# A change to a kernel

A Trainium2 kernel in Tile for eight cores. Each change is traced through the code before it is run; then its result is given, and at the end why.

## The inputs

From the reference program:

~~~python
kernel_name = 'mk_audio_tower_d1_tok_audfeat2048_r4_d5baf7'
~~~

The reference program's inputs, by name, type and shape, before any split over the cores:

~~~text
x: bfloat16 [8, 750, 320]
L0_tok_ln_pre_g: bfloat16 [640]
L0_tok_ln_pre_b: bfloat16 [640]
L0_tok_router_w: bfloat16 [8, 640]
L0_tok_router_b: bfloat16 [8]
L0_tok_shared_w12: bfloat16 [256, 640]
L0_tok_shared_w3: bfloat16 [512, 128]
L0_tok_experts_w12: bfloat16 [8, 256, 640]
L0_tok_experts_w3: bfloat16 [8, 512, 128]
L0_tok_ln_post_g: bfloat16 [512]
L0_tok_ln_post_b: bfloat16 [512]
L0_attn_Wq: bfloat16 [2048, 512]
L0_attn_bq: bfloat16 [2048]
L0_attn_Wk: bfloat16 [512, 512]
L0_attn_bk: bfloat16 [512]
L0_attn_Wv: bfloat16 [512, 512]
L0_attn_bv: bfloat16 [512]
L0_attn_Wo: bfloat16 [512, 2048]
L0_ffn_gate_w: bfloat16 [8, 512]
L0_ffn_w_gate: bfloat16 [8, 512, 352]
L0_ffn_w_up: bfloat16 [8, 512, 352]
L0_ffn_w_down: bfloat16 [8, 352, 512]
L0_ffn_shgate_w: bfloat16 [512]
L0_ffn_shw_gate: bfloat16 [512, 704]
L0_ffn_shw_up: bfloat16 [512, 704]
L0_ffn_shw_down: bfloat16 [704, 512]
~~~

## The kernel

This version passes the check below. Lines that stand in the diff are not repeated here, as marked.

~~~python
# ... lines 1 to 4 stand in the diff
F32 = mybir.dt.float32
F16 = mybir.dt.float16
ACT = mybir.ActivationFunctionType
ALU = mybir.AluOpType
AX = mybir.AxisListType
T = 375
NT = [128, 128, 119]
E = 8
HF = 352
HS = 704
CAP = 128
NS = E * CAP
LIM = 128
def input_shard_spec():
    return {"x": (("core_a", "core_b", "hbm"), None, None)}
def kernel(tc, ins, outs):
    nc = tc.nc
    out = outs[0]
    x = ins["x"]
    with tc.sbuf_pool(name="w", bufs=1) as wp, tc.sbuf_pool(name="c", bufs=1) as cp, \
            tc.sbuf_pool(name="s", bufs=2) as sp, tc.psum_pool(name="ps", bufs=1) as psp, \
            tc.tile_pool(name="dram", bufs=1, space=bass.MemoryType.DRAM) as dp:
        def bank(tag, bufs, shape, dt):
            t = psp.tile([128, 512 if dt == F32 else 1024], dt, name=tag, tag=tag, bufs=bufs)
            f = 1
            for v in shape[1:]:
                f *= v
            t = t[0:shape[0], 0:f]
            return t.rearrange("p (a b) -> p a b", a=shape[1]) if len(shape) == 3 else t
        def mm(shape, dt=F32):
            return bank("mm", 4, shape, dt)
        def acct(shape, dt=F32):
            return bank("acc", 3, shape, dt)
        def sm(shape, dt=F32):
# ... lines 39 to 73 stand in the diff
        wvT = aw.tile([128, 4, 512], BF, name="wvT")
        wqT = aw.tile([128, 4, 2048], BF, name="wqT")
        woT = aw.tile([128, 16, 512], BF, name="woT")
        wgf = wp.tile([128, 4 * E * HF + 32], BF, name="wg")
        wuf = wp.tile([128, 4 * E * HF + 32], BF, name="wu")
        nc.vector.memset(wgf[:, 4 * E * HF:], 0.0)
        nc.vector.memset(wuf[:, 4 * E * HF:], 0.0)
        wg = wgf[:, 0:4 * E * HF].rearrange("p (k e h) -> p k e h", k=4, e=E)
        wu = wuf[:, 0:4 * E * HF].rearrange("p (k e h) -> p k e h", k=4, e=E)
        swg = wp.tile([128, 4, HS], BF, name="swg")
# ... lines 84 to 94 stand in the diff
        nc.sync.dma_start_transpose(out=wvT[:], in_=ins["L0_attn_Wv"][:, :])
        nc.sync.dma_start_transpose(out=wqT[:], in_=ins["L0_attn_Wq"][:, :])
        nc.sync.dma_start_transpose(out=woT[:], in_=ins["L0_attn_Wo"][:, :])
        nc.sync.dma_start(out=swg[:], in_=ins["L0_ffn_shw_gate"].rearrange("(k p) h -> p k h", p=128))
        nc.sync.dma_start(out=swu[:], in_=ins["L0_ffn_shw_up"].rearrange("(k p) h -> p k h", p=128))
        nc.sync.dma_start(out=swd[:, 0:5, :], in_=ins["L0_ffn_shw_down"][0:640, :].rearrange("(k p) h -> p k h", p=128))
        nc.sync.dma_start(out=swd[0:64, 5, :], in_=ins["L0_ffn_shw_down"][640:704, :])
        for k in range(4):
            nc.sync.dma_start(out=wg[:, k, :, :], in_=ins["L0_ffn_w_gate"][:, k * 128:(k + 1) * 128, :].rearrange("e p h -> p e h"))
            nc.sync.dma_start(out=wu[:, k, :, :], in_=ins["L0_ffn_w_up"][:, k * 128:(k + 1) * 128, :].rearrange("e p h -> p e h"))
        def stats(src_chunks, n, eps):
            st = sp.tile([128, len(src_chunks), 6], F32, name="st", bufs=3)
            for c, a in enumerate(src_chunks):
                nc.vector.bn_stats(out=st[:n, c, :], in_=a)
# ... lines 109 to 159 stand in the diff
        nc.scalar.copy(rwT[:], p[:])
        rgb = cp.tile([128, 2, 5, 8], F32, name="rgb")
        rg = cp.tile([128, 5, 32], BF, name="rg")
        for v in range(2):
            nc.gpsimd.tensor_tensor(out=rgb[:, v], in0=rwT[:], in1=colv[:, v * 5:v * 5 + 5].unsqueeze(2).to_broadcast([128, 5, 8]), op=ALU.mult)
            nc.gpsimd.tensor_copy(rg[:, :, v * 16:v * 16 + 8], rgb[:, v])
            nc.gpsimd.tensor_tensor(out=rg[:, :, v * 16 + 8:v * 16 + 16], in0=rgb[:, v], in1=rg[:, :, v * 16:v * 16 + 8], op=ALU.subtract)
        xT = tp.tile([128, 5, 384], BF, name="xT", tag="xa")
        for k in range(5):
            p = mm([128, 384], BF)
            for i in range(3):
                nc.tensor.transpose(p[:, i * 128:(i + 1) * 128], xt[:, i, k * 128:(k + 1) * 128], idb[:])
            nc.scalar.copy(xT[:, k, :], p[:])
        pr = sm([128, 4, 32])
# ... lines 174 to 183 stand in the diff
                nc.tensor.transpose(p[:, i * 128:(i + 1) * 128], n16[:, i, k * 128:(k + 1) * 128], idh[:])
            if k % 2 == 0:
                nc.scalar.activation(out=nxT[:, k, :], in_=p[:], func=ACT.Identity, scale=colv[:, k:k + 1], bias=colv[:, 5 + k:6 + k])
# ... lines 187 to 208 stand in the diff
        nc.scalar.activation(out=ex[:], in_=ex[:], func=ACT.Exp)
        nc.vector.tensor_tensor(out=mk[:], in0=lg[:], in1=mx[:, :, 1:2].to_broadcast([128, 3, 8]), op=ALU.is_ge)
        nc.vector.tensor_reduce(out=z[:], in_=ex[:], axis=AX.X, op=ALU.add)
        nc.vector.tensor_mul(ex[:], ex[:], mk[:])
# ... lines 213 to 219 stand in the diff
            g = mm([128, T])
            u = mm([128, T])
            for k in range(5):
# ... lines 223 to 241 stand in the diff
        va = cp.tile([128, 3, 4, 130], BF, name="va")
        nc.gpsimd.memset(va[:, :, :, 128:130], 1.0)
        h = cp.tile([128, 3, 512], F32, name="h", tag="hn")
        def w3_stage(i):
            n = NT[i]
            acc = acct([128, 512])
            for q, e in enumerate(order):
                nc.tensor.matmul(acc[:n, :], lhsT=actT[:, e, i * 128:i * 128 + n], rhs=w3T[:, 0, e * 512:(e + 1) * 512],
                                 start=q == 0, stop=q == 8)
            mv, rs = stats([acc[:n, :]], n, 1e-6)
            nc.vector.scalar_tensor_tensor(out=h[:n, i, :], in0=acc[:n, :], scalar=mv[:n, 0:1], in1=pg[:n, :],
                                           op0=ALU.subtract, op1=ALU.mult)
# ... lines 254 to 260 stand in the diff
            for k in range(4):
# ... lines 262 to 279 stand in the diff
            kv_stage(i)
        tp.release()
        wdp = tc.alloc_tile_pool(name="wdp", bufs=1)
        tp2 = tc.alloc_tile_pool(name="att", bufs=1)
        wd = wdp.tile([128, E, 3, 512], BF, name="wd")
        for j in range(2):
            nc.sync.dma_start(out=wd[:, :, j, :], in_=ins["L0_ffn_w_down"][:, j * 128:(j + 1) * 128, :].rearrange("e p h -> p e h"))
        nc.sync.dma_start(out=wd[0:96, :, 2, :], in_=ins["L0_ffn_w_down"][:, 256:352, :].rearrange("e p h -> p e h"))
        attT = tp2.tile([128, 16, 384], BF, name="attT")
        sqT = tp2.tile([128, 8, T], BF, name="sqT")
        kv = cp.tile([128, 4, 130], BF, name="kv")
        def kv_group(g):
            pkv = acct([128, 130])
            for i in range(3):
                n = NT[i]
                nc.tensor.matmul(pkv[:], lhsT=sk[:n, i, g * 128:(g + 1) * 128], rhs=va[:n, i, g, :], start=i == 0, stop=i == 2)
            nc.vector.tensor_copy(kv[:, g, :], pkv[:])
        def q_head(hh):
            pq = mm([128, T])
            for k in range(4):
                nc.tensor.matmul(pq[:], lhsT=wqT[:, k, hh * 128:(hh + 1) * 128], rhs=lT[:, k, 0:T], start=k == 0, stop=k == 3)
            eq = sp.tile([128, T], BF, name="eq")
            nc.scalar.activation(out=eq[:], in_=pq[:], func=ACT.Relu, scale=-1.0, bias=nbq[:, hh:hh + 1])
            nc.scalar.activation(out=eq[:], in_=eq[:], func=ACT.Exp, scale=-1.0)
            nc.vector.scalar_tensor_tensor(out=sqT[:, hh % 8, :], in0=pq[:], scalar=bq1[:, hh:hh + 1], in1=eq[:], op0=ALU.add, op1=ALU.max)
        def att_group(g, i):
            n = NT[i]
            pn = sm([128, 4])
            for j in range(4):
                hh = g * 4 + j
                nc.tensor.matmul(pn[:n, j:j + 1], lhsT=sqT[:, hh % 8, i * 128:i * 128 + n], rhs=kv[:, g, 128:129], start=True, stop=True)
            rn = sp.tile([128, 4], F32, name="rn", bufs=3)
            nc.vector.tensor_scalar_add(rn[:n], pn[:n], 1e-6)
            nc.vector.reciprocal(rn[:n], rn[:n])
            po = acct([128, 4, 128])
            for j in range(4):
                hh = g * 4 + j
                nc.tensor.matmul(po[:n, j, :], lhsT=sqT[:, hh % 8, i * 128:i * 128 + n], rhs=kv[:, g, 0:128], start=True, stop=True)
            if n < 128:
                at = tp2.tile([128, 512], BF, name="at2", bufs=2)
                nc.gpsimd.memset(at[96:128, :], 0.0)
            else:
                at = tp2.tile([128, 512], BF, name="at", bufs=3)
            nc.vector.tensor_mul(at[:n, :].rearrange("p (j e) -> p j e", j=4), po[:n],
                                 rn[:n].unsqueeze(2).to_broadcast([n, 4, 128]))
            nc.sync.dma_start_transpose(out=attT[:, g * 4:(g + 1) * 4, i * 128:(i + 1) * 128], in_=at[:])
        for g in range(4):
            q_head(g * 4)
            q_head(g * 4 + 1)
            if g == 0:
                for gg in range(4):
                    kv_group(gg)
            else:
                att_group(g - 1, 0)
            q_head(g * 4 + 2)
            if g > 0:
                att_group(g - 1, 1)
# ... lines 337 to 372 stand in the diff
            nc.vector.tensor_sub(l2lo[:n, :], l2n[:n, :], l2[:n, i, :])
            return l2lo
        def l2_stage(i, l2lo):
            n = NT[i]
            p = mm([128, 4, 128], F16)
            for k in range(4):
                nc.tensor.transpose(p[:, k, :], l2[:, i, k * 128:(k + 1) * 128], idh[:])
            nc.scalar.copy(l2T[:, :, i * 128:(i + 1) * 128], p[:])
            p = mm([128, 4, 128], F16)
            for k in range(4):
                nc.tensor.transpose(p[:, k, :], l2lo[:, k * 128:(k + 1) * 128], idh[:])
            loT = sp.tile([128, 4, 128], F16, name="loT", bufs=2)
            nc.vector.tensor_copy(loT[:], p[:])
            pl = sm([128, 9])
            for k in range(4):
# ... lines 388 to 431 stand in the diff
            g = mm([128, t1 - t0])
            u = mm([128, t1 - t0])
            for k in range(4):
                nc.tensor.matmul(g[:m], lhsT=swg[:, k, sl], rhs=l2T[:, k, t0:t1], start=k == 0, stop=k == 3)
            for k in range(4):
                nc.tensor.matmul(u[:m], lhsT=swu[:, k, sl], rhs=l2T[:, k, t0:t1], start=k == 0, stop=k == 3)
            s = sp.tile([128, 384], BF, name="s", bufs=3)
            nc.scalar.activation(out=s[:m, 0:t1 - t0], in_=g[:m], func=ACT.Silu)
            nc.vector.tensor_mul(shT[:m, j, t0:t1], s[:m, 0:t1 - t0], u[:m])
        for j in range(6):
            shared_gu(j, 0, 256)
            if j == 2:
                l2_stage(2, lo2)
        for j in range(6):
            shared_gu(j, 256, T)
        pt = sm([128, 8])
        for j in range(3):
            nc.tensor.matmul(pt[:], lhsT=ones[:NT[j], :], rhs=msk[:NT[j], j, :], start=j == 0, stop=j == 2)
        cnt = cp.tile([128, 1], F32, name="cnt")
        cnti = cp.tile([128, 1], mybir.dt.int32, name="cnti")
        nc.vector.tensor_reduce(out=cnt[:], in_=pt[:], axis=AX.X, op=ALU.max)
        nc.vector.tensor_copy(cnti[:], cnt[:])
        def shared_down(i):
            n = NT[i]
            acc = acct([128, 512])
            for j in range(6):
# ... lines 458 to 465 stand in the diff
            for (dst, wf) in ((g, wgf), (u, wuf)):
                for j in range(3):
                    for k in range(4):
                        c = (k * E + e) * HF + j * 128
                        nc.tensor.matmul(dst[:, j * 128:(j + 1) * 128], lhsT=wf[:, c:c + 128], rhs=xgT[:, k, e * CAP:(e + 1) * CAP],
                                         start=k == 0, stop=k == 3)
            s = sp.tile([128, 384], BF, name="s", bufs=3)
            nc.scalar.activation(out=s[:], in_=g[:], func=ACT.Silu)
            a = sp.tile([128, 384], BF, name="a", bufs=3)
            nc.vector.tensor_mul(a[:], s[:], u[:])
            return a
        def expert_down(e, a):
            y = acct([128, 512])
            for j in range(3):
                m = min(128, HF - j * 128)
                nc.tensor.matmul(y[:], lhsT=a[:m, j * 128:(j + 1) * 128], rhs=wd[:m, e, j, :], start=j == 0, stop=j == 2)
            ys = sp.tile([128, 512], BF, name="ys", bufs=3)
            if e % 2 == 0:
                nc.scalar.copy(ys[:], y[:])
            else:
                nc.vector.tensor_copy(ys[:], y[:])
            nc.sync.dma_start(out=yd[e * CAP:(e + 1) * CAP, :], in_=ys[:])
        prev = None
        for e in range(E):
            a = expert_gu(e)
            if prev is not None:
                expert_down(e - 1, prev)
            prev = a
        shared_down(0)
        expert_down(E - 1, prev)
        shared_down(1)
        shared_down(2)
        for i in range(3):
            n = NT[i]
# ... lines 500 to 506 stand in the diff
            fw = sp.tile([128, 2], F32, name="fw")
            fo = sp.tile([128, 2, 8], F32, name="fo")
# ... lines 509 to 522 stand in the diff
                    m = min(128, HF - j * 128)
                    sl = slice(j * 128, j * 128 + m)
                    g = mm([128, T])
                    u = mm([128, T])
                    for k in range(4):
                        nc.tensor.matmul(g[:m], lhsT=wg[:, k, e, sl], rhs=l2T[:, k, 0:T], start=k == 0, stop=k == 3)
                    for k in range(4):
# ... lines 530 to 536 stand in the diff
                    nc.scalar.activation(out=s[:m, 0:T], in_=g[:m], func=ACT.Silu)
                    a = sp.tile([128, 384], BF, name="a", bufs=3)
                    nc.vector.tensor_mul(a[:m, 0:T], s[:m, 0:T], u[:m])
                    nc.vector.tensor_mul(a[:m, 0:T], a[:m, 0:T], cbs[:m])
                    for i in range(3):
                        n = NT[i]
                        nc.tensor.matmul(acc[i][:n, :], lhsT=a[:m, i * 128:i * 128 + n], rhs=wd[:m, e, j, :],
                                         start=e == 0 and j == 0, stop=e == E - 1 and j == 2)
            for i in range(3):
                n = NT[i]
                nc.vector.tensor_add(h2[:n, i, :], acc[i][:n, :], h2[:n, i, :])
# ... lines 548 to 565 stand in the diff
~~~

## The check

Each version is built for the chip and then run in the instruction-level simulator with its race detector on. The run must end, and the outputs must be finite and agree with the reference within bounds. A version can fail by a data race, a semaphore race, a deadlock, NaN or inf, wrong values, a read of memory that it has not written, or a refusal by the build. The simulator fills memory that was never written with NaN and refuses most reads of bytes that still belong to an earlier tile. Tile gives a tile its slot at its first write; tiles of one tag take their slots in the order in which the code first writes them, while other ready work may be reordered; a deadlock over slots is found when the kernel is built.

## Change 1, to the kernel above

~~~diff
--- before.py
+++ after.py
@@ -1,4 +1,4 @@
-from concourse import mybir
+from concourse import libnrt, mybir
 import concourse.bass as bass
 from concourse.masks import make_identity
 BF = mybir.dt.bfloat16
@@ -39,35 +39,32 @@
             return bank("sm", 1, shape, dt)
         aw = tc.alloc_tile_pool(name="aw", bufs=1)
         tp = tc.alloc_tile_pool(name="tok", bufs=1)
+        pid = nc.partition_id()
         idb = cp.tile([128, 128], BF, name="idb")
         make_identity(nc, idb[:])
         idh = cp.tile([128, 128], F16, name="idh")
-        nc.gpsimd.tensor_copy(idh[:], idb[:])
+        nc.vector.tensor_copy(idh[:], idb[:])
         mhalf = cp.tile([128, 1], F32, name="mhalf")
-        nc.gpsimd.memset(mhalf[:], -0.5)
+        nc.vector.memset(mhalf[:], -0.5)
         ones = cp.tile([128, 128], BF, name="ones")
         nc.vector.memset(ones[:], 1.0)
         xt = tp.tile([128, 3, 640], BF, name="xt")
-        nc.vector.memset(xt[96:128, 2, :], 0.0)
         xr = x[0].rearrange("(t two) d -> t (two d)", two=2)
         nc.sync.dma_start(out=xt[:, 0, :], in_=xr[0:128, :])
-        nc.scalar.dma_start(out=xt[:, 1, :], in_=xr[128:256, :])
+        nc.sync.dma_start(out=xt[:, 1, :], in_=xr[128:256, :])
         nc.sync.dma_start(out=xt[0:119, 2, :], in_=xr[256:375, :])
-        rows = cp.tile([26, 128], BF, name="rows")
+        nc.sync.dma_start(out=xt[119:128, 2, :], in_=xr[0:9, :])
+        rows = cp.tile([10, 128], BF, name="rows")
+        rowb = cp.tile([16, 128], BF, name="rowb")
+        rw = cp.tile([8, 640], BF, name="rw")
+        rb_bc = cp.tile([128, 8], BF, name="rb_bc")
+        gw = cp.tile([9, 512], BF, name="gw")
+        pg = cp.tile([128, 512], BF, name="pg")
+        pb = cp.tile([128, 512], BF, name="pb")
+        bkv = cp.tile([1, 1024], BF, name="bkv")
         nc.scalar.dma_start(out=rows[0:5, :], in_=ins["L0_tok_ln_pre_g"].rearrange("(k p) -> k p", p=128))
         nc.scalar.dma_start(out=rows[5:10, :], in_=ins["L0_tok_ln_pre_b"].rearrange("(k p) -> k p", p=128))
-        nc.scalar.dma_start(out=rows[10:26, :], in_=ins["L0_attn_bq"].rearrange("(k p) -> k p", p=128))
-        rw = cp.tile([8, 640], BF, name="rw")
         nc.scalar.dma_start(out=rw[:], in_=ins["L0_tok_router_w"][:, :])
-        rb_bc = cp.tile([128, 8], BF, name="rb_bc")
-        nc.scalar.dma_start(out=rb_bc[:], in_=ins["L0_tok_router_b"][:].partition_broadcast(128))
-        gw = cp.tile([9, 512], BF, name="gw")
-        nc.scalar.dma_start(out=gw[0:8, :], in_=ins["L0_ffn_gate_w"][:, :])
-        nc.scalar.dma_start(out=gw[8:9, :], in_=ins["L0_ffn_shgate_w"][:].unsqueeze(0))
-        pg = cp.tile([128, 512], BF, name="pg")
-        pb = cp.tile([128, 512], BF, name="pb")
-        bk = cp.tile([128, 512], BF, name="bk")
-        bv = cp.tile([128, 512], BF, name="bv")
         w12T = tp.tile([128, 5, 9 * 256], BF, name="w12T")
         w3T = tp.tile([128, 1, 9 * 512], BF, name="w3T")
         wkT = aw.tile([128, 4, 512], BF, name="wkT")
@@ -84,11 +81,17 @@
         swu = wp.tile([128, 4, HS], BF, name="swu")
         swd = wp.tile([128, 6, 512], BF, name="swd")
         nc.sync.dma_start_transpose(out=w12T[:, :, 2048:2304], in_=ins["L0_tok_shared_w12"][:, :])
+        nc.sync.dma_start(out=rb_bc[:], in_=ins["L0_tok_router_b"][:].partition_broadcast(128))
         w12f = ins["L0_tok_experts_w12"].rearrange("e r d -> (e r) d")
         for e in range(0, E, 2):
             nc.sync.dma_start_transpose(out=w12T[:, :, e * 256:(e + 2) * 256], in_=w12f[e * 256:(e + 2) * 256, :])
-        for t_, n_ in ((pg, "L0_tok_ln_post_g"), (pb, "L0_tok_ln_post_b"), (bk, "L0_attn_bk"), (bv, "L0_attn_bv")):
+        for t_, n_ in ((pg, "L0_tok_ln_post_g"), (pb, "L0_tok_ln_post_b")):
             nc.sync.dma_start(out=t_[:], in_=ins[n_][:].partition_broadcast(128))
+        nc.sync.dma_start(out=bkv[:, 0:512], in_=ins["L0_attn_bk"][:].unsqueeze(0))
+        nc.sync.dma_start(out=bkv[:, 512:1024], in_=ins["L0_attn_bv"][:].unsqueeze(0))
+        nc.sync.dma_start(out=rowb[:], in_=ins["L0_attn_bq"].rearrange("(k p) -> k p", p=128))
+        nc.sync.dma_start(out=gw[0:8, :], in_=ins["L0_ffn_gate_w"][:, :])
+        nc.sync.dma_start(out=gw[8:9, :], in_=ins["L0_ffn_shgate_w"][:].unsqueeze(0))
         nc.sync.dma_start_transpose(out=w3T[:, :, 4096:4608], in_=ins["L0_tok_shared_w3"][:, :])
         nc.sync.dma_start_transpose(out=w3T[:, :, 0:4096], in_=ins["L0_tok_experts_w3"].rearrange("e o h -> (e o) h"))
         nc.sync.dma_start_transpose(out=wkT[:], in_=ins["L0_attn_Wk"][:, :])
@@ -109,51 +112,48 @@
             mv = sp.tile([128, 2], F32, name="mv", bufs=3)
             nc.vector.bn_aggr(out=mv[:n, :], in_=st[:n])
             rs = sp.tile([128, 1], F32, name="rs", bufs=3)
-            nc.gpsimd.tensor_scalar_add(rs[:n], mv[:n, 1:2], eps)
+            nc.vector.tensor_scalar_add(rs[:n], mv[:n, 1:2], eps)
             nc.gpsimd.tensor_tensor(out=rs[:n], in0=rs[:n], in1=mhalf[:n], op=ALU.pow)
             return mv, rs
         def normalize(dst, src, mv, rs, n):
             nc.vector.tensor_scalar(out=dst, in0=src, scalar1=mv[:n, 0:1], scalar2=rs[:n, 0:1],
                                     op0=ALU.subtract, op1=ALU.mult)
-        colv = cp.tile([128, 26], F32, name="colv")
+        def normalize_act(dst, src, mv, rs, n):
+            nm = sp.tile([128, 1], F32, name="nm", bufs=3)
+            nc.vector.scalar_tensor_tensor(out=nm[:n], in0=mv[:n, 0:1], scalar=-1.0, in1=rs[:n], op0=ALU.mult, op1=ALU.mult)
+            nc.scalar.activation(out=dst, in_=src, func=ACT.Identity, scale=rs[:n, 0:1], bias=nm[:n, 0:1])
+        colv = cp.tile([128, 10], F32, name="colv")
         bq1 = cp.tile([128, 16], F32, name="bq1")
         nbq = cp.tile([128, 16], F32, name="nbq")
         rwT = cp.tile([128, 5, 8], BF, name="rwT")
         gwT = cp.tile([128, 4, 9], BF, name="gwT")
         nxT = tp.tile([128, 5, 384], F16, name="nxT")
         n16 = cp.tile([128, 3, 640], F16, name="n16", tag="hn")
-        combT = cp.tile([9, 2, 384], F16, name="combT")
+        combT = cp.tile([16, 384], F16, name="combT")
         ln = cp.tile([128, 3, 512], F16, name="ln")
-        sel = cp.tile([9, 9, 128], BF, name="sel")
-        nmean = cp.tile([128, 3], F32, name="nmean")
-        rstd = cp.tile([128, 3], F32, name="rstd")
+        sel = cp.tile([16, 8, 128], BF, name="sel")
         c1 = cp.tile([128, 8], F32, name="c1")
         c0 = cp.tile([128, 8], F32, name="c0")
         prs = cp.tile([128, 4, 32], F32, name="prs")
+        mvs, rss = [], []
         for i in range(3):
             mv, rs = stats([xt[:, i, 0:320], xt[:, i, 320:640]], 128, 1e-6)
             normalize(n16[:, i, :], xt[:, i, :], mv, rs, 128)
-            nc.gpsimd.tensor_scalar_mul(nmean[:, i:i + 1], mv[:, 0:1], -1.0)
-            nc.gpsimd.tensor_copy(rstd[:, i:i + 1], rs[:])
-        nc.gpsimd.memset(sel[:], 1.0)
-        nc.gpsimd.affine_select(out=sel[:], in_=sel[:], compare_op=ALU.is_equal, fill=0.0, base=0,
-                                pattern=[[-1, 9], [0, 128]], channel_multiplier=1)
-        nc.gpsimd.memset(ln[96:128, 2, :], 0.0)
+            mvs.append(mv)
+            rss.append(rs)
         tri = cp.tile([128, 128], BF, name="tri")
         nc.gpsimd.affine_select(out=tri[:], in_=ones[:], compare_op=ALU.is_gt, fill=0.0, base=0,
                                 pattern=[[1, 128]], channel_multiplier=-1)
         iota8 = cp.tile([128, 8], F32, name="iota8")
         nc.gpsimd.iota(iota8[:], pattern=[[1, 8]], base=0, channel_multiplier=0, allow_small_or_imprecise_dtypes=True)
         zt = sp.tile([128, 512], F16, name="zt", tag="l2lo", bufs=3)
-        nc.gpsimd.memset(zt[:], 0.0)
+        nc.vector.memset(zt[:], 0.0)
         xg = dp.tile([NS, 512], F16, name="xg")
         yd = dp.tile([NS, 512], BF, name="yd")
-        nc.gpsimd.dma_start(out=xg[:].rearrange("(s p) d -> p s d", p=128), in_=zt[:].unsqueeze(1).to_broadcast([128, 8, 512]))
-        p = mm([128, 26], BF)
-        nc.tensor.transpose(p[:], rows[:], idb[0:26, 0:26])
+        nc.sync.dma_start(out=xg[:].rearrange("(s p) d -> p s d", p=128), in_=zt[:].unsqueeze(1).to_broadcast([128, 8, 512]))
+        p = mm([128, 10], BF)
+        nc.tensor.transpose(p[:], rows[:], idb[0:10, 0:10])
         nc.scalar.copy(colv[:], p[:])
-        nc.gpsimd.tensor_scalar_add(bq1[:], colv[:, 10:26], 1.0)
-        nc.gpsimd.tensor_scalar_mul(nbq[:], colv[:, 10:26], -1.0)
         p = mm([128, 5, 8], BF)
         for k in range(5):
             nc.tensor.transpose(p[:, k, :], rw[:, k * 128:(k + 1) * 128], idb[0:8, 0:8])
@@ -174,10 +174,6 @@
         for i in range(4):
             for k in range(5):
                 nc.tensor.matmul(pr[:, i, :], lhsT=xT[:, k, i * 128:(i + 1) * 128] if i < 3 else ones[:], rhs=rg[:, k, :], start=k == 0, stop=k == 4)
-        p = mm([128, 4, 10], BF)
-        for k in range(4):
-            nc.tensor.transpose(p[:, k, 0:9], gw[:, k * 128:(k + 1) * 128], idb[0:9, 0:9])
-        nc.scalar.copy(gwT[:], p[:, :, 0:9])
         for k in range(5):
             p = acct([128, 384], F16)
             for i in range(3):
@@ -187,22 +183,21 @@
             else:
                 nc.vector.tensor_scalar(out=nxT[:, k, :], in0=p[:], scalar1=colv[:, k:k + 1], scalar2=colv[:, 5 + k:6 + k],
                                         op0=ALU.mult, op1=ALU.add)
-        lgm = cp.tile([128, 3, 8], F32, name="lgm")
         lg = cp.tile([128, 3, 8], F32, name="lg")
         mx = cp.tile([128, 3, 8], F32, name="mx")
         ex = cp.tile([128, 3, 8], F32, name="ex")
         mk = cp.tile([128, 3, 8], F32, name="mk")
         z = cp.tile([128, 3], F32, name="z")
         d = cp.tile([128, 3], F32, name="d")
-        comb = cp.tile([128, 3, 8], F16, name="comb")
+        comb = cp.tile([128, 3, 16], F16, name="comb")
         nc.vector.tensor_copy(prs[:], pr[:])
         nc.vector.tensor_add(lg[:], prs[:, 0:3, 0:8], prs[:, 0:3, 8:16])
-        nc.vector.tensor_add(c1[:], prs[:, 3, 0:8], prs[:, 3, 8:16])
+        nc.vector.scalar_tensor_tensor(out=c1[:], in0=prs[:, 3, 0:8], scalar=-1.0, in1=prs[:, 3, 8:16], op0=ALU.mult, op1=ALU.subtract)
         nc.vector.tensor_add(c0[:], prs[:, 3, 16:24], prs[:, 3, 24:32])
         nc.vector.tensor_add(c0[:], c0[:], rb_bc[:])
         for i in range(3):
-            nc.vector.scalar_tensor_tensor(out=lg[:, i, :], in0=c1[:], scalar=nmean[:, i:i + 1], in1=lg[:, i, :], op0=ALU.mult, op1=ALU.add)
-            nc.vector.scalar_tensor_tensor(out=lg[:, i, :], in0=lg[:, i, :], scalar=rstd[:, i:i + 1], in1=c0[:], op0=ALU.mult, op1=ALU.add)
+            nc.vector.scalar_tensor_tensor(out=lg[:, i, :], in0=c1[:], scalar=mvs[i][:, 0:1], in1=lg[:, i, :], op0=ALU.mult, op1=ALU.add)
+            nc.vector.scalar_tensor_tensor(out=lg[:, i, :], in0=lg[:, i, :], scalar=rss[i][:, 0:1], in1=c0[:], op0=ALU.mult, op1=ALU.add)
         for i in range(3):
             nc.vector.max(out=mx[:, i, :], in_=lg[:, i, :])
         nc.vector.tensor_sub(ex[:], lg[:], mx[:, :, 0:1].to_broadcast([128, 3, 8]))
@@ -213,7 +208,11 @@
         nc.vector.tensor_reduce(out=d[:], in_=ex[:], axis=AX.X, op=ALU.add)
         nc.vector.scalar_tensor_tensor(out=d[:], in0=z[:], scalar=1e-20, in1=d[:], op0=ALU.mult, op1=ALU.add)
         nc.vector.reciprocal(d[:], d[:])
-        nc.vector.tensor_mul(comb[:], ex[:], d[:].unsqueeze(2).to_broadcast([128, 3, 8]))
+        nc.vector.tensor_mul(ex[:], ex[:], d[:].unsqueeze(2).to_broadcast([128, 3, 8]))
+        nc.vector.tensor_copy(comb[:, :, 0:8], ex[:])
+        nc.vector.tensor_sub(comb[:, :, 8:16], ex[:], comb[:, :, 0:8])
+        nc.scalar.copy(sel[:], idb[0:16, 0:8].unsqueeze(2).to_broadcast([16, 8, 128]))
+        nc.vector.tensor_add(sel[:], sel[:], idb[0:16, 8:16].unsqueeze(2).to_broadcast([16, 8, 128]))
         actT = tp.tile([128, 9, 384], F16, name="actT", tag="xa")
         order = [8] + list(range(8))
         for q, e in enumerate(order):
@@ -223,19 +222,30 @@
                 nc.tensor.matmul(g[:], lhsT=w12T[:, k, e * 256:e * 256 + 128], rhs=nxT[:, k, 0:T], start=k == 0, stop=k == 4)
             for k in range(5):
                 nc.tensor.matmul(u[:], lhsT=w12T[:, k, e * 256 + 128:e * 256 + 256], rhs=nxT[:, k, 0:T], start=k == 0, stop=k == 4)
+            if q == 4:
+                p = sm([128, 16], BF)
+                nc.tensor.transpose(p[:], rowb[:], idb[0:16, 0:16])
+                nc.vector.tensor_scalar_add(bq1[:], p[:], 1.0)
+                nc.vector.tensor_scalar_mul(nbq[:], p[:], -1.0)
+            if q == 5:
+                p = sm([128, 4, 10], BF)
+                for k in range(4):
+                    nc.tensor.transpose(p[:, k, 0:9], gw[:, k * 128:(k + 1) * 128], idb[0:9, 0:9])
+                nc.vector.tensor_copy(gwT[:], p[:, :, 0:9])
             if q == 1:
-                pc = sm([8, 384], F16)
+                pc = sm([16, 384], F16)
                 for i in range(3):
                     nc.tensor.transpose(pc[:, i * 128:(i + 1) * 128], comb[:, i, :], idh[:])
-                nc.vector.tensor_copy(combT[0:8, 0, :], pc[:])
-            s = sp.tile([128, T], F16, name="st_", bufs=3)
+                nc.vector.tensor_copy(combT[:], pc[:])
+            s = sp.tile([128, T], F32, name="st_", bufs=2)
             nc.scalar.activation(out=s[:], in_=g[:], func=ACT.Silu)
             if e < 8:
                 cb = acct([128, T])
-                nc.tensor.matmul(cb[:], lhsT=sel[0:8, e, :], rhs=combT[0:8, 0, 0:T], start=True, stop=True)
+                nc.tensor.matmul(cb[:], lhsT=sel[:, e, :], rhs=combT[:, 0:T], start=True, stop=True)
                 nc.vector.tensor_mul(s[:], s[:], cb[:])
             nc.vector.tensor_mul(actT[:, e, 0:T], s[:], u[:])
         tiles = list(range(3))
+        nc.gpsimd.memset(ln[96:128, 2, :], 0.0)
         lT = cp.tile([128, 4, 384], F16, name="lT")
         sk = cp.tile([128, 3, 512], BF, name="sk")
         nc.gpsimd.memset(sk[96:128, 2, :], 0.0)
@@ -254,7 +264,7 @@
             nc.vector.scalar_tensor_tensor(out=h[:n, i, :], in0=h[:n, i, :], scalar=rs[:n, 0:1], in1=pb[:n, :],
                                            op0=ALU.mult, op1=ALU.add)
             mv, rs = stats([h[:n, i, :]], n, 1e-5)
-            normalize(ln[:n, i, :], h[:n, i, :], mv, rs, n)
+            normalize_act(ln[:n, i, :], h[:n, i, :], mv, rs, n)
         def kv_stage(i):
             n = NT[i]
             p = mm([128, 4, 128], F16)
@@ -262,18 +272,16 @@
                 nc.tensor.transpose(p[:, k, :], ln[:, i, k * 128:(k + 1) * 128], idh[:])
             nc.scalar.copy(lT[:, :, i * 128:(i + 1) * 128], p[:])
             pk = mm([128, 512])
-            for k in range(4):
-                nc.tensor.matmul(pk[:n, :], lhsT=lT[:, k, i * 128:i * 128 + n], rhs=wkT[:, k, :], start=k == 0, stop=k == 3)
             pv = mm([128, 512])
-            for k in range(4):
-                nc.tensor.matmul(pv[:n, :], lhsT=lT[:, k, i * 128:i * 128 + n], rhs=wvT[:, k, :], start=k == 0, stop=k == 3)
-            kp = sp.tile([128, 512], F32, name="kp")
-            nc.vector.tensor_add(kp[:n], pk[:n], bk[:n])
+            for c, (pp, wt) in enumerate(((pk, wkT), (pv, wvT))):
+                nc.tensor.matmul(pp[:n, :], lhsT=ones[0:1, 0:n], rhs=bkv[:, c * 512:(c + 1) * 512], start=True, stop=False)
+                for k in range(4):
+                    nc.tensor.matmul(pp[:n, :], lhsT=lT[:, k, i * 128:i * 128 + n], rhs=wt[:, k, :], start=False, stop=k == 3)
             ek = sp.tile([128, 512], BF, name="ek")
-            nc.scalar.activation(out=ek[:n], in_=kp[:n], func=ACT.Relu, scale=-1.0)
+            nc.scalar.activation(out=ek[:n], in_=pk[:n], func=ACT.Relu, scale=-1.0)
             nc.scalar.activation(out=ek[:n], in_=ek[:n], func=ACT.Exp, scale=-1.0)
-            nc.vector.tensor_add(va[:n, i, :, 0:128], pv[:n].rearrange("p (g e) -> p g e", g=4), bv[:n].rearrange("p (g e) -> p g e", g=4))
-            nc.vector.scalar_tensor_tensor(out=sk[:n, i, :], in0=kp[:n], scalar=1.0, in1=ek[:n], op0=ALU.add, op1=ALU.max)
+            nc.vector.scalar_tensor_tensor(out=sk[:n, i, :], in0=pk[:n], scalar=1.0, in1=ek[:n], op0=ALU.add, op1=ALU.max)
+            nc.scalar.copy(va[:n, i, :, 0:128], pv[:n].rearrange("p (g e) -> p g e", g=4))
         for i in tiles:
             w3_stage(i)
         for i in tiles:
@@ -337,36 +345,39 @@
             q_head(g * 4 + 3)
             if g > 0:
                 att_group(g - 1, 2)
-        for i in range(3):
-            att_group(3, i)
         h2 = h
         l2 = ln
         l2T = lT
-        hl = cp.tile([128, 3, 8], F32, name="hl")
         hm = cp.tile([128, 3, 8], F32, name="hm")
+        scat = []
+        base8 = cp.tile([1, 8], BF, name="base8")
+        nc.gpsimd.tensor_scalar_mul(base8[:], iota8[0:1, :], float(CAP))
+        lim8 = cp.tile([128, 8], F32, name="lim8")
+        nc.gpsimd.tensor_scalar(out=lim8[:], in0=iota8[:], scalar1=float(CAP), scalar2=float(LIM), op0=ALU.mult, op1=ALU.add)
+        ok2 = cp.tile([128, 3, 2], F32, name="ok2")
+        wk = cp.tile([128, 3, 2], F32, name="wk")
+        slotg = cp.tile([128, 3, 2], mybir.dt.uint32, name="slotg")
         hi8 = cp.tile([128, 3, 8], mybir.dt.uint32, name="hi8")
-        hif = cp.tile([128, 3, 2], F32, name="hif")
         oh = cp.tile([128, 3, 2, 8], F32, name="oh")
         msk = cp.tile([128, 3, 8], BF, name="msk")
         th = cp.tile([128, 3, 2], F32, name="th")
         tw = cp.tile([128, 3, 2], F32, name="tw")
         wts = cp.tile([128, 3, 3], F32, name="wts")
         op = cp.tile([128, 3, 2, 8], F32, name="op")
-        pk2 = cp.tile([128, 3, 2], F32, name="pk2")
-        ov = cp.tile([128, 3, 2], F32, name="ov")
+        ov = cp.tile([128, 3, 8], F32, name="ov")
         sl2 = cp.tile([128, 3, 2], F32, name="sl2")
         slot = cp.tile([128, 3, 2], mybir.dt.uint32, name="slot")
-        nc.gpsimd.memset(slot[:], 0)
-        def wo_stage(i):
-            n = NT[i]
-            pw = acct([128, 512])
-            for hh in range(16):
+        def wo_part(pw, i, h0, h1):
+            n = NT[i]
+            for hh in range(h0, h1):
                 nc.tensor.matmul(pw[:n], lhsT=attT[:, hh, i * 128:i * 128 + n], rhs=woT[:, hh, :], start=hh == 0, stop=hh == 15)
+        def wo_post(pw, i):
+            n = NT[i]
             nc.vector.tensor_add(h2[:n, i, :], pw[:n], h[:n, i, :])
             mv, rs = stats([h2[:n, i, :]], n, 1e-5)
+            normalize(l2[:n, i, :], h2[:n, i, :], mv, rs, n)
             l2n = sp.tile([128, 512], F32, name="kp")
-            normalize(l2n[:n, :], h2[:n, i, :], mv, rs, n)
-            nc.scalar.copy(l2[:n, i, :], l2n[:n, :])
+            normalize_act(l2n[:n, :], h2[:n, i, :], mv, rs, n)
             l2lo = sp.tile([128, 512], F16, name="l2lo", tag="l2lo", bufs=3)
             if n < 128:
                 nc.gpsimd.memset(l2lo[96:128, :], 0.0)
@@ -388,44 +399,54 @@
                 nc.tensor.matmul(pl[:], lhsT=l2T[:, k, i * 128:(i + 1) * 128], rhs=gwT[:, k, :], start=k == 0, stop=False)
             for k in range(4):
                 nc.tensor.matmul(pl[:], lhsT=loT[:, k, :], rhs=gwT[:, k, :], start=False, stop=k == 3)
-            nc.vector.tensor_copy(hl[:, i, :], pl[:, 0:8])
-            nc.vector.max(out=hm[:, i, :], in_=hl[:, i, :])
-            nc.vector.max_index(out=hi8[:, i, :], in_max=hm[:, i, :], in_values=hl[:, i, :])
-            nc.vector.tensor_copy(hif[:, i, :], hi8[:, i, 0:2])
+            nc.vector.max(out=hm[:, i, :], in_=pl[:, 0:8])
+            nc.vector.max_index(out=hi8[:, i, :], in_max=hm[:, i, :], in_values=pl[:, 0:8])
+            nc.scalar.activation(out=tw[:, i, 1:2], in_=pl[:, 8:9], func=ACT.Tanh, scale=0.5)
             nc.vector.tensor_tensor(out=oh[:, i], in0=iota8[:].unsqueeze(1).to_broadcast([128, 2, 8]),
-                                    in1=hif[:, i, :].unsqueeze(2).to_broadcast([128, 2, 8]), op=ALU.is_equal)
+                                    in1=hi8[:, i, 0:2].unsqueeze(2).to_broadcast([128, 2, 8]), op=ALU.is_equal)
             nc.vector.tensor_add(msk[:, i, :], oh[:, i, 0, :], oh[:, i, 1, :])
+            pp = sm([128, 8])
+            nc.tensor.matmul(pp[:], lhsT=ones[0:1, :], rhs=base8[0:1, :], start=True, stop=False)
+            for j in range(i):
+                nc.tensor.matmul(pp[:], lhsT=ones[:], rhs=msk[:, j, :], start=False, stop=False)
+            nc.tensor.matmul(pp[:], lhsT=tri[:n, :], rhs=msk[:n, i, :], start=False, stop=True)
+            nc.vector.tensor_tensor(out=ov[:, i, :], in0=pp[:], in1=lim8[:], op=ALU.is_ge)
+            nc.vector.scalar_tensor_tensor(out=ov[:, i, :], in0=ov[:, i, :], scalar=4096.0, in1=pp[:], op0=ALU.mult, op1=ALU.add)
+            nc.vector.tensor_tensor(out=op[:, i], in0=oh[:, i], in1=ov[:, i, :].unsqueeze(1).to_broadcast([128, 2, 8]), op=ALU.mult)
+            nc.vector.tensor_reduce(out=sl2[:, i, :], in_=op[:, i], axis=AX.X, op=ALU.add)
+            nc.vector.tensor_copy(slot[:, i, :], sl2[:, i, :])
+            for k in range(2):
+                scat.append(nc.gpsimd.indirect_dma_start(
+                    out=xg[:], out_offset=bass.IndirectOffsetOnAxis(ap=slot[:n, i, k:k + 1], axis=0),
+                    in_=l2[:n, i, :], in_offset=None, bounds_check=NS - 1, oob_is_err=False))
             nc.vector.tensor_sub(th[:, i, 0:1], hm[:, i, 0:1], hm[:, i, 1:2])
-            nc.vector.tensor_copy(th[:, i, 1:2], pl[:, 8:9])
-            nc.scalar.activation(out=tw[:, i, :], in_=th[:, i, :], func=ACT.Tanh, scale=0.5)
+            nc.scalar.activation(out=tw[:, i, 0:1], in_=th[:, i, 0:1], func=ACT.Tanh, scale=0.5)
             nc.gpsimd.tensor_scalar(out=wts[:, i, 0:1], in0=tw[:, i, 0:1], scalar1=0.5, scalar2=0.5, op0=ALU.mult, op1=ALU.add)
             nc.gpsimd.tensor_scalar(out=wts[:, i, 1:2], in0=tw[:, i, 0:1], scalar1=-0.5, scalar2=0.5, op0=ALU.mult, op1=ALU.add)
             nc.gpsimd.tensor_scalar(out=wts[:, i, 2:3], in0=tw[:, i, 1:2], scalar1=0.5, scalar2=0.5, op0=ALU.mult, op1=ALU.add)
-            pp = sm([128, 8])
-            for j in range(i):
-                nc.tensor.matmul(pp[:], lhsT=ones[:], rhs=msk[:, j, :], start=j == 0, stop=False)
-            nc.tensor.matmul(pp[:], lhsT=tri[:n, :], rhs=msk[:n, i, :], start=i == 0, stop=True)
-            nc.vector.tensor_tensor(out=op[:, i], in0=oh[:, i], in1=pp[:].unsqueeze(1).to_broadcast([128, 2, 8]), op=ALU.mult)
-            nc.vector.tensor_reduce(out=pk2[:, i, :], in_=op[:, i], axis=AX.X, op=ALU.add)
-            nc.vector.scalar_tensor_tensor(out=sl2[:, i, :], in0=hif[:, i, :], scalar=float(CAP), in1=pk2[:, i, :], op0=ALU.mult, op1=ALU.add)
-            nc.vector.tensor_scalar(out=ov[:, i, :], in0=pk2[:, i, :], scalar1=float(LIM), scalar2=4096.0, op0=ALU.is_ge, op1=ALU.mult)
-            nc.vector.tensor_add(slot[:, i, :], sl2[:, i, :], ov[:, i, :])
-            for k in range(2):
-                ins_ = nc.gpsimd.indirect_dma_start(
-                    out=xg[:], out_offset=bass.IndirectOffsetOnAxis(ap=slot[:n, i, k:k + 1], axis=0),
-                    in_=l2[:n, i, :], in_offset=None, bounds_check=NS - 1, oob_is_err=False)
-                tc.add_to_no_dep_group("scatter", ins_.ins)
-        lo0 = wo_stage(0)
-        lo1 = wo_stage(1)
+            nc.gpsimd.tensor_scalar(out=ok2[:, i, :], in0=sl2[:, i, :], scalar1=4096.0, scalar2=None, op0=ALU.is_lt)
+            nc.gpsimd.tensor_tensor(out=wk[:, i, :], in0=wts[:, i, 0:2], in1=ok2[:, i, :], op=ALU.mult)
+            nc.gpsimd.tensor_scalar(out=slotg[:, i, :], in0=sl2[:, i, :], scalar1=float(NS - 1), scalar2=None, op0=ALU.min)
+        pw = [mm([128, 512]) for i in range(3)]
+        wo_part(pw[0], 0, 0, 8)
+        for i in range(3):
+            att_group(3, i)
+        wo_part(pw[0], 0, 8, 12)
+        wo_part(pw[1], 1, 0, 12)
+        wo_part(pw[0], 0, 12, 16)
+        lo0 = wo_post(pw[0], 0)
+        wo_part(pw[1], 1, 12, 16)
+        lo1 = wo_post(pw[1], 1)
+        wo_part(pw[2], 2, 0, 8)
         l2_stage(0, lo0)
-        lo2 = wo_stage(2)
+        wo_part(pw[2], 2, 8, 16)
+        lo2 = wo_post(pw[2], 2)
         l2_stage(1, lo1)
         tp2.release()
         f2 = tc.alloc_tile_pool(name="ffn", bufs=1)
         shT = f2.tile([128, 6, 384], BF, name="shT")
         xgT = f2.tile([128, 4, NS], F16, name="xgT")
         yg = f2.tile([128, 6, 512], BF, name="yg")
-        nc.gpsimd.memset(yg[:], 0.0)
         def shared_gu(j, t0, t1):
             m = min(128, HS - j * 128)
             sl = slice(j * 128, j * 128 + m)
@@ -458,8 +479,13 @@
                 m = min(128, HS - j * 128)
                 nc.tensor.matmul(acc[:n, :], lhsT=shT[:m, j, i * 128:i * 128 + n], rhs=swd[:m, j, :], start=j == 0, stop=j == 5)
             nc.vector.scalar_tensor_tensor(out=h2[:n, i, :], in0=acc[:n, :], scalar=wts[:n, i, 2:3], in1=h2[:n, i, :], op0=ALU.mult, op1=ALU.add)
+        for a_ in range(6):
+            for b_ in range(a_):
+                tc.declare_no_dep(scat[a_].ins, scat[b_].ins, reason="every token has a slot of its own")
         for e in range(0, E, 2):
-            nc.sync.dma_start_transpose(out=xgT[:, :, e * CAP:(e + 2) * CAP], in_=xg[e * CAP:(e + 2) * CAP, :])
+            ld = nc.sync.dma_start_transpose(out=xgT[:, :, e * CAP:(e + 2) * CAP], in_=xg[e * CAP:(e + 2) * CAP, :])
+            for a_ in range(6):
+                tc.add_manual_dep(ld.ins, scat[a_].ins.name, mybir.DependencyInfo(mybir.DependencyClass.Sync, mybir.DependencyReason.DATA), reason="gathered rows")
         def expert_gu(e):
             g = mm([128, 384])
             u = mm([128, 384])
@@ -500,7 +526,7 @@
             for k in range(2):
                 nc.gpsimd.indirect_dma_start(
                     out=yg[:n, i * 2 + k, :], out_offset=None, in_=yd[:],
-                    in_offset=bass.IndirectOffsetOnAxis(ap=slot[:n, i, k:k + 1], axis=0), bounds_check=NS - 1, oob_is_err=False)
+                    in_offset=bass.IndirectOffsetOnAxis(ap=slotg[:n, i, k:k + 1], axis=0), bounds_check=NS - 1, oob_is_err=False)
         over = nc.values_load(cnti[0:1, 0:1], min_val=0, max_val=T)
         with tc.If(over > LIM):
             fc = sp.tile([128, 3, 8], F16, name="fc", bufs=1)
@@ -509,14 +535,14 @@
             nc.vector.memset(fc[96:128, 2, :], 0.0)
             for i in range(3):
                 n = NT[i]
-                nc.vector.tensor_scalar(out=fw[:n], in0=pk2[:n, i, :], scalar1=float(LIM), scalar2=None, op0=ALU.is_ge)
+                nc.vector.tensor_scalar(out=fw[:n], in0=sl2[:n, i, :], scalar1=4096.0, scalar2=None, op0=ALU.is_ge)
                 nc.vector.tensor_mul(fw[:n], fw[:n], wts[:n, i, 0:2])
                 nc.vector.tensor_tensor(out=fo[:n], in0=oh[:n, i], in1=fw[:n].unsqueeze(2).to_broadcast([n, 2, 8]), op=ALU.mult)
                 nc.vector.tensor_add(fc[:n, i, :], fo[:n, 0, :], fo[:n, 1, :])
             pc = sm([8, 384], F16)
             for i in range(3):
                 nc.tensor.transpose(pc[:, i * 128:(i + 1) * 128], fc[:, i, :], idh[:])
-            nc.vector.tensor_copy(combT[0:8, 1, :], pc[:])
+            nc.vector.tensor_copy(combT[0:8, :], pc[:])
             acc = [acct([128, 512]) for i in range(3)]
             for e in range(E):
                 for j in range(3):
@@ -530,7 +556,7 @@
                         nc.tensor.matmul(u[:m], lhsT=wu[:, k, e, sl], rhs=l2T[:, k, 0:T], start=k == 0, stop=k == 3)
                     if j == 0:
                         cb = sm([128, T])
-                        nc.tensor.matmul(cb[:], lhsT=sel[0:8, e, :], rhs=combT[0:8, 1, 0:T], start=True, stop=True)
+                        nc.tensor.matmul(cb[:], lhsT=sel[0:8, e, :], rhs=combT[0:8, 0:T], start=True, stop=True)
                         cbs = sp.tile([128, T], BF, name="cbs")
                         nc.scalar.copy(cbs[:], cb[:])
                     s = sp.tile([128, 384], BF, name="s", bufs=3)
@@ -548,18 +574,34 @@
         mine = sk
         for i in range(3):
             n = NT[i]
-            nc.vector.scalar_tensor_tensor(out=h2[:n, i, :], in0=yg[:n, i * 2, :], scalar=wts[:n, i, 0:1], in1=h2[:n, i, :], op0=ALU.mult, op1=ALU.add)
-            nc.vector.scalar_tensor_tensor(out=mine[:n, i, :], in0=yg[:n, i * 2 + 1, :], scalar=wts[:n, i, 1:2], in1=h2[:n, i, :], op0=ALU.mult, op1=ALU.add)
+            nc.vector.scalar_tensor_tensor(out=h2[:n, i, :], in0=yg[:n, i * 2, :], scalar=wk[:n, i, 0:1], in1=h2[:n, i, :], op0=ALU.mult, op1=ALU.add)
+            nc.vector.scalar_tensor_tensor(out=mine[:n, i, :], in0=yg[:n, i * 2 + 1, :], scalar=wk[:n, i, 1:2], in1=h2[:n, i, :], op0=ALU.mult, op1=ALU.add)
         f2.release()
         wdp.release()
         aw.release()
         f3 = tc.alloc_tile_pool(name="fin", bufs=1)
         every = [f3.tile([128, 8, 512], BF, name=f"every{i}") for i in range(3)]
+        inv = {libnrt.physical_to_logical_core_id(p, 0): p for p in range(128)}
+        every_aps = [t[:] for t in every]
         for i in range(3):
             n = NT[i]
-            with tc.collective(replica_groups=[list(range(8))], shared_outs=[every[i][:]], sems=1) as cc:
-                (recv,) = cc.sems
-                inc = cc.remote_dma_broadcast_einops(every[i][:], mine[:, i, :], remote_sem=recv, repeat="R p f -> S p R f")
-                cc.wait_inc(recv, inc, acquire=[every[i][:]])
-            nc.sync.dma_start(out=out[:, i * 128:i * 128 + n, :].rearrange("b t d -> t b d"), in_=every[i][:n, :, :])
+            nc.sync.dma_start(out=out[0, i * 128:i * 128 + n, :], in_=mine[:n, i, :])
+        with tc.collective(replica_groups=[list(range(8))], shared_outs=every_aps, sems=3) as cc:
+            for arm in tc.SwitchCoreId([mybir.EngineType.Pool], n=128):
+                r = arm.logical % 8
+                root = inv[arm.logical - r]
+                to = libnrt.PhysicalAddress.from_phys(root)
+                for i in range(3):
+                    if r > 0:
+                        cc.remote_dma(every[i][:, r, :], mine[:, i, :], remote_sem=cc.sems[i], pid=to.pnc, routing_id=to.rid,
+                                      dma_engine_mask=libnrt.get_dma_mask_from_physical(arm.pa.phys, root))
+                if r == 0:
+                    cc.wait_entry_barrier(synchronizes=every_aps)
+                    for i in range(3):
+                        inc = sum(bin(libnrt.get_dma_mask_from_physical(inv[arm.logical + v], root)).count("1") for v in range(1, 8))
+                        cc.wait_inc(cc.sems[i], inc, acquire=[every[i][:]])
+        with tc.If(pid == 0):
+            for i in range(3):
+                n = NT[i]
+                nc.sync.dma_start(out=out[1:8, i * 128:i * 128 + n, :].rearrange("b t d -> t b d"), in_=every[i][:n, 1:8, :])
         f3.release()
~~~

### Trace

1. The hunks in order.
- Imports: `libnrt` is added. Constants: `pid` is added, and `idh`, `mhalf` move to VectorE.
- `xt[119:128, 2, :]` is loaded from `xr[0:9]` instead of zeroed. `rows` shrinks to 10 rows, and `rowb`, `bkv` are new.
- `stats` and `normalize_act`; `mvs`, `rss` replace `nmean`, `rstd`.
- `zt` is set on VectorE and the zero fill of `xg` goes to sync.
- `comb` becomes 16 wide, `combT` `[16, 384]`, and `sel` is built from `idb`.
- The transposes of `rowb` and `gw` move into trips q = 4 and 5, in tag `sm`. `st_` becomes F32 with bufs=2.
- `kv_stage` adds its bias by a K=1 matmul.
- `wo_stage` is split over three `mm` tiles.
- Slots come from `pp` with `base8`. Scatter dependencies use `declare_no_dep` and manual edges.
- Gathers use `slotg` and `wk`; the memset of `yg` goes.
- The broadcast becomes sends to a root core.

2. Padding rows. Is `xt[119:128, 2, :]` ever unwritten? `dma_start(out=xt[119:128, 2, :], in_=xr[0:9, :])` writes nine rows of 640, and the other loads write 0:119. All 128 rows are therefore finite for `stats(..., 128, ...)`. Tokens 375 to 383 reach `comb` and `xT`, but the expert products use `0:T`, so the copies go no further.

3. Statistics kept in a list. `mv` and `rs` have bufs=3 and the loop makes exactly three. `lg` reads `mvs[i]`, `rss[i]` before `w3_stage` calls `stats` a fourth time, and that write waits for those readers. `c1` is now (x·−1) − y, so multiplying by the positive mean gives what the old `nmean` with positive `c1` gave.

4. Router weights. `comb[:, :, 0:8]` is the F16 value and `8:16` the residue. `sel[p, e, :]` is idb[p,e] + idb[p,8+e], so row e and row 8+e are one, and K=16 sums both halves. At q = 0, e = 8 and `combT` is not read. At q = 1 the transposes and the copy into all 16 rows come before the `cb` matmul. The fallback uses rows 0:8 of `sel`, where only p = e is one.

5. The single `sm` bank. Its order is `pr`, `pc` (q=1), `rowb` (q=4), `gw` (q=5), each read by VectorE before the next first write. The `gw` transposes put nine 2-byte outputs at a pitch of ten. The Trainium skill's PSUM page says a 2-byte transpose writes pairs as words and an odd last slot is paired with zero. The pitch of 20 bytes puts that spare half-word in column 9, which `p[:, :, 0:9]` does not read. `bq1` and `nbq` are complete before `q_head`.

6. `kv_stage`. The group is `ones[0:1, 0:n]` by `bkv` with start=True, then four matmuls with start=False, the last stopping. `pk` and `pv` are separate `mm` banks. `pk` is read by ScalarE and by VectorE; Tile orders two engines on one bank, so no collision follows. `va` columns 128:130 keep their memset, and `ln[96:128, 2]` is still zeroed before `w3_stage(2)` writes rows 0:119.

7. Three open output sums. Could `pw` starve `mm`? First writes go `pw[0]`, `pw[1]`, `pw[2]`, then the two `p` tiles of `l2_stage(0)`. The first `p` takes the fourth slot; the second takes that of `pw[0]`, whose only reader, `tensor_add` in `wo_post(pw[0], 0)`, is earlier. In `l2_stage(1)` the next tile takes that of `pw[1]`, already read. No cycle. Heads 0:8 of tile 0 come from groups 0 and 1, heads 8:12 from group 2, both issued in the loop, and 12:16 follow `att_group(3, i)`. Each sum has its own bank, so no start flag clears another's bits.

8. Gate reads from PSUM. `max` and `max_index` each take one PSUM tensor. `pl[:, 8:9]` goes through ScalarE. All readers precede `pp`, which takes the same bank. `oh` compares F32 `iota8` with uint32 `hi8`, which VectorE converts; values below 8 are exact.

9. Slots. `base8` is 0, 128, ..., 896, exact in bf16. At i = 0, `pp` is 128e plus the triangle count; at i = 2 two `ones` matmuls add the full tiles first. `lim8` is 128e + 128. A token at expert 7 with count 128 gives 1024 ≥ 1024, hence 5120, which the bounds check drops. A kept token is below 1024. `ok2` tests 4096 and `slotg` clamps to 1023. All of `yd` is written by the eight `expert_down` calls, so the clamped gather reads finite data and `wk` is 0. Every row `yg[:n]` is in bounds and written, so the removed memset leaves no unread gap.

10. Scatters. Could removing the edges among the six lose the order after the zero fill? The first scatter depends on the fill, and the Pool queue issues it only after that wait; the later ones come behind on the same queue. Both scatters of one tile become ready together from the same `slot` write, in code order. Their rows differ, since a token has two experts and each position is unique. The loads gain a Sync edge to all six, so no load rests only on the last scatter. The unseen point is what the builder keeps for the edge to the fill, which this queue order covers.

11. Zero source. `zt` shares tag `l2lo`, bufs=3; `lo2` is the fourth and waits for the fill's read. It was needed long before, so nothing cycles.

12. Send to root. Root r = 0 waits on three semaphores, each for the mask counts of the seven senders, and senders use the same mask function with the same pair. Each sender writes `every[i][:, r, :]`, r = 1..7; the root reads `1:8`. Row 0 is never written and never read. `mine` rows 119:128 of tile 2 hold the memset of `sk`, so the full-partition send reads written bytes. The root sends nothing and calls `wait_entry_barrier`; `shared_outs` declares the destinations, and `acquire` orders the final DMA.

13. Outputs. Every core writes `out[0]`; only `pid == 0` writes `out[1:8]`. Cores 1 to 7 would hold their own shard in row 0. Whether the check compares any core but the first is not in the printed lines; the code treats core 0 as holder of the result. On core 0 the full tensor is right.

14. Space. `bk`, `bv` (2 KiB) give way to `bkv` (2 KiB); `combT` and `sel` lose about 1 KiB; `st_` gains 750 bytes and `rowb` 256. The total stays near its former value.

15. No step reached a failure. The riskiest access is the root's read of `every`, closed by `cc.wait_inc(cc.sems[i], inc, acquire=[every[i][:]])`, with the scatters next. The forecast is a pass, with the residue of doubt on outputs of the other cores and on the hand-counted increments.

Verdict before the run: it passes the check (chance of passing: 73 in 100).

### Result

The version passed the check.

## Why change 1 passed

A near version produced NaN or inf:

~~~text
concourse.bass_interp.WorkerFailure: Worker process crashed during simulation: 1 (exit code 1), 2 (exit code 1), 3 (exit code 1), 4 (exit code 1), 5 (exit code 1), 6 (exit code 1), 7 (exit code 1), 8 (exit code 1)
Worker 1 raised bass_rust.NonfiniteError: mm_672 has 4608 nan elements, 7.03125%
(The other workers' errors are in this exception's `raised`, and on stderr.)
~~~

From that version to this one:

~~~diff
--- before.py
+++ after.py
@@ -40,4 +40,5 @@
         aw = tc.alloc_tile_pool(name="aw", bufs=1)
         tp = tc.alloc_tile_pool(name="tok", bufs=1)
+        pid = nc.partition_id()
         idb = cp.tile([128, 128], BF, name="idb")
         make_identity(nc, idb[:])
@@ -245,4 +246,5 @@
             nc.vector.tensor_mul(actT[:, e, 0:T], s[:], u[:])
         tiles = list(range(3))
+        nc.gpsimd.memset(ln[96:128, 2, :], 0.0)
         lT = cp.tile([128, 4, 384], F16, name="lT")
         sk = cp.tile([128, 3, 512], BF, name="sk")
@@ -599,6 +601,7 @@
                         inc = sum(bin(libnrt.get_dma_mask_from_physical(inv[arm.logical + v], root)).count("1") for v in range(1, 8))
                         cc.wait_inc(cc.sems[i], inc, acquire=[every[i][:]])
-        for i in range(3):
-            n = NT[i]
-            nc.sync.dma_start(out=out[1:8, i * 128:i * 128 + n, :].rearrange("b t d -> t b d"), in_=every[i][:n, 1:8, :])
+        with tc.If(pid == 0):
+            for i in range(3):
+                n = NT[i]
+                nc.sync.dma_start(out=out[1:8, i * 128:i * 128 + n, :].rearrange("b t d -> t b d"), in_=every[i][:n, 1:8, :])
         f3.release()
~~~

The easiest place to break is the padding of the last token tile. `normalize_act(ln[:n, i, :], ...)` writes 119 rows for i = 2, but `kv_stage(2)` transposes `ln[:, i, ...]`, all 128 rows. The change removes the early `nc.gpsimd.memset(ln[96:128, 2, :], 0.0)` and puts it back after the expert loop, before `w3_stage`. It zeroes rows 96 to 127; Tile orders the overlapping write of rows 96 to 118 after it, so rows 119 to 127 stay zero.

The near version lacks that line. The checker's rule, that unwritten memory holds NaN, makes rows 119 to 127 NaN. Nine rows become nine columns in each of four transposed blocks, over 128 partitions: 9 × 4 × 128 = 4608. The view `p[:]` of that `mm` tile, which `nc.scalar.copy` reads, has 128 × 512 = 65536 elements, and 4608 of them is 7.03125%, the message's figures. The message does not name the source line, but its figures fit `p` of `kv_stage(2)`, the first `mm` tile that takes these rows of `ln`.

The near version also lacks `with tc.If(pid == 0):`. There every core would store `every[i][:n, 1:8, :]`, which only the root core receives. The message stops before that; its effect is not run.

On a chip. No chip run of this version is shown, and a pass in the simulator leaves that open.

The trace in hindsight. Step 6 decided it: "`ln[96:128, 2]` is still zeroed before `w3_stage(2)` writes rows 0:119". Step 13 noted the second line that differs, `pid == 0`. Step 15 ranked the read of `every` as riskiest; the near run shows the padding rows failed first.

Step 12 is false in "Root r = 0 waits on three semaphores": `cc.wait_inc` only declares the count and executes nothing here; the later read of `every` waits, as the step's own last sentence about `acquire` implies.

The pass settles, for the checker, step 13's doubt about outputs on other cores, step 15's about the increment counts and step 10's about the edge to the fill. Step 10 rested partly on the builder's unseen handling.

To carry over. When a memset of padding rows is moved, check that it still comes before the partial write and the full-tile transpose that reads those rows; when only a root receives data, check that only the root reads it.
